# A change to a kernel

A Trainium2 kernel in raw Bass. Each change is traced through the code before it is run; then its result is given, and at the end why.

## The inputs

The reference program's inputs, by name, type and shape:

~~~text
x: float32 [6250, 128]
src: int32 [200000]
dst: int32 [200000]
edge_weight: float32 [200000]
L0_gnn_weight: float32 [3, 128, 128]
L0_gnn_w_ih: float32 [384, 128]
L0_gnn_w_hh: float32 [384, 128]
L0_gnn_b_ih: float32 [384]
L0_gnn_b_hh: float32 [384]
L1_gnn_W0: float32 [128, 128]
L1_gnn_b0: float32 [128]
L1_gnn_W1: float32 [128, 128]
L1_gnn_b1: float32 [128]
L1_gnn_W2: float32 [128, 128]
L1_gnn_b2: float32 [128]
~~~

## The kernel

This version passes the check below. Parts that the changes do not touch are left out, as marked.

~~~python
from contextlib import ExitStack
import concourse.bass as bass
from concourse import mybir
F32 = mybir.dt.float32
I32 = mybir.dt.int32
I16 = mybir.dt.int16
F16 = mybir.dt.float16
BF16 = mybir.dt.bfloat16
ALU = mybir.AluOpType
ACT = mybir.ActivationFunctionType
P = 128
N_NODES = 6250
N_EDGES = 200000
N_LAYERS = 3
EPS = 1e-5
NORM_BOUND = 12.0
TINY = 2.0 ** -100
EXPONENT = 0x7F800000
MAGNITUDE = 0x7FFFFFFF
ONE_EXP = 1 << 23
BIAS = 127
HALF_TOP = 14
TILES = -(-N_NODES // P)
NODES = TILES * P
FULL = N_NODES // P
TAIL = N_NODES - FULL * P
GROUPS = 14
GW = NODES // GROUPS
SUB = GW // 4
# ... lines 30 to 32 left out
ROW = TILES * SUB
SIZE = STRIPS * P * ROW
SLAB_TILES = [(0, 13), (13, 25), (25, 37), (37, 49)]
SLABS = len(SLAB_TILES)
SH = 13
HALF_TILES = [(0, 25), (25, 49)]
HALVES = len(HALF_TILES)
HH = 25
WIN = 2
# ... lines 42 to 44 left out
LANES = 112
GATHERS = NODES // WIN // LANES
# ... lines 47 to 56 left out
UNIT = 4
UNITS = BATCH // UNIT
WPARTS = 3
KINDS = 1 + WPARTS
SPAN = WIN * LANES
STRIP_BATCHES = SUB // WIN // BATCH
STRIPS_PER_GATHER = SPAN // SUB
BATCHES = STRIPS_PER_GATHER * STRIP_BATCHES
GATES_AT = 1
FIRST_BATCH = 1
PAIRS = GROUPS // 2
# ... lines 68 to 79 stand in the diff
    with ctx:
        def sb(name, shape, dt=F32):
            return ctx.enter_context(nc.sbuf_tensor(name, shape, dt))
        def sem(name):
            return ctx.enter_context(nc.semaphore(name))
# ... lines 85 to 92 left out
        xT = sb("xT", [P, NODES])
# ... lines 94 to 97 left out
        Y = sb("Y", [P, TILES, P])
        ring_flat = sb("ring", [P, (WIN * STRIPS_PER_GATHER + 1) * ROW])[:, :]
        ident = sb("ident", [P, P])
        aggS = [gate_buffer(0), gate_buffer(1)]
        r_t, z_t, t_t, n_t = (gate_buffer(i) for i in range(2, 6))
        w_raw = sb("w_raw", [P, N_LAYERS, P])
        gru_raw = shared[:, NODES:NODES + 6 * P].rearrange("p (k f) -> p k f", f=P)
        wT = sb("wT", [P, 9, P])
        gw = sb("gw", [P, N_LAYERS, P])
        late = sb("late", [P, 3 * P])
        wcur, w_abs, w_row = (late[:, i * P:(i + 1) * P] for i in range(3))
# ... lines 109 to 111 left out
        bg = sb("bg", [P, 3])
        bcur = sb("bcur", [P, 1])
        warm = sb("warm", [P, 1])
        eps_t = sb("eps_t", [P, 1])
        averager = sb("averager", [P, P])
        halves = averager[:, 0:6 * PT].rearrange("p (k e) -> p k e", e=6)
        moments = averager[:, 6 * PT:8 * PT].rearrange("p (k e) -> p k e", e=2)
        deviations = averager[:, 8 * PT:9 * PT]
# ... lines 120 to 125 stand in the diff
        bound = sb("bound", [P, 1])
        expo = sb("expo", [P, 1], I32)
        scale = sb("scale", [P, 1], I32)
        unscale = sb("unscale", [P, 1], I32)
# ... lines 130 to 151 left out
        earlier = sb("earlier", [EB, EB])
# ... lines 153 to 168 left out
        w_r, same, both, junk = (fallback(i) for i in range(2, 6))
        tjunk = fallback(6, F32, STRIPS - 1)
        ps = ctx.enter_context(nc.psum_tensor("ps", [P, 8, 512], F32))
# ... lines 172 to 192 left out
        s_ye1 = sem("s_ye1")
        s_keep = sem("s_keep")
        s_kept = sem("s_kept")
        s_yp = sem("s_yp")
        s_ye = sem("s_ye")
# ... lines 198 to 200 left out
        s_rz = sem("s_rz")
        s_gv = sem("s_gv")
# ... lines 203 to 216 left out
        s_sc = sem("s_sc")
        s_bnd = sem("s_bnd")
        s_yh = sem("s_yh")
# ... lines 220 to 239 left out
        s_norm0 = sem("s_norm0")
# ... lines 241 to 250 left out
        s_bmm = sem("s_bmm")
        s_bev = sem("s_bev")
# ... lines 253 to 258 stand in the diff
        s_fgv = sem("s_fgv")
        s_fn = sem("s_fn")
        s_slab_h = [sem(f"s_slab_h{i}") for i in range(2 * HALVES)]
        s_used_h = sem("s_used_h")
        s_act = sem("s_act")
# ... lines 264 to 266 left out
        GV = 5
# ... lines 268 to 280 left out
        NEAR_AT = 12
        OWN_STEPS = 3
# ... lines 283 to 290 stand in the diff
        LAST_ACT = 5
        def sc_base(l):
            return SC_FIRST + SC * (l - 1) if l else 0
        def y_base(l, per_first):
            return per_first + NC * (l - 1) if l else 0
        strip_w = ring_flat[:, 0:2 * STRIPS_PER_GATHER * ROW].rearrange("p (r b h c) -> p r b h c", r=2, h=TILES, c=SUB)
# ... lines 297 to 329 left out
        def sources_of(par):
            return edges_now[:, par, :, 0:1].rearrange("p e o -> p (e o)").bitcast(I32)
# ... lines 332 to 337 stand in the diff
        def in_units(v):
            return v.rearrange("p (q j d) -> p q d j", d=WIN, j=UNIT)
        def by_unit(v):
            return v.rearrange("p (q j d) -> p q j d", d=WIN, j=UNIT)
        Y_high = y_flat[:, 0:NODES // 2].bitcast(F16).rearrange("p (t f) -> p t f", f=P)
        Y_low = y_flat[:, NODES // 2:NODES].bitcast(F16).rearrange("p (t f) -> p t f", f=P)
# ... lines 344 to 348 left out
        def tile_cols(t, n=1):
            return slice(t * P, (t + n) * P)
        block = ctx.enter_context(nc.Block())
        @block.sync
        def _(sp):
# ... lines 354 to 403 left out
            with sp.If(fits):
# ... lines 405 to 407 left out
                def stream_counts(l, i, r, s):
                    h0, h1 = HALF_TILES[s]
                    sp.wait_ge(s_used_h, HALVES * (GROUPS * l + 2 * i + r) + s + 1)
                    sp.dma_start(ring_h[:, r, s, :, 0:h1 - h0, :].rearrange("p u h c -> p u (h c)"),
                                 strips(adj_h)[:, bass.ds(2 * PARTS * i + PARTS * r, PARTS), h0 * SUB:h1 * SUB])\
                      .then_inc(s_slab_h[HALVES * r + s], 16)
                for r in range(2):
# ... lines 415 to 422 stand in the diff
                for i in range(PAIRS):
                    for r in range(2):
                        for s in range(HALVES):
# ... lines 426 to 604 left out
        def _(pe):
# ... lines 606 to 618 left out
            def node_major(layer, w):
                for j, (c, n) in enumerate(CHUNKS):
                    pe.wait_ge(s_ye, START + NC * layer + max(j - 1, 0))
                    for k in range(n):
                        mm = pe.matmul(ps[:, 6 + j % 2, k * P:(k + 1) * P], xT[:, tile_cols(c + k)], w,
                                       start=True, stop=True)
# ... lines 625 to 635 stand in the diff
            def gates(n, par, g):
# ... lines 637 to 643 stand in the diff
                pe.matmul(ps[:, 4, 0:GW], wT[:, 2, :], aggS[par], start=True, stop=True)
                pe.matmul(ps[:, 5, 0:GW], wT[:, 5, :], xg, start=True, stop=True).then_inc(s_gate, 1)
            def gru_layers(first, layers):
                with pe.Fori(0, layers) as l:
                    n0 = l * GROUPS
                    pe.wait_ge(s_gv, START + GV * n0)
# ... lines 650 to 660 left out
            def layer_norm(which):
# ... lines 662 to 669 left out
                for g in range(GROUPS):
                    pe.wait_ge(s_sq, which * GROUPS + g + 1)
                    mm = pe.matmul(ps[:, 2, 0:GW], row_averager[:, GROUPS - 1 - g:GROUPS - 1 - g + P], group(y_flat, g),
                                   start=(g == 0), stop=(g == GROUPS - 1))
                mm.then_inc(s_var, 1)
                pe.wait_ge(s_rec, which + 1)
                for g in range(GROUPS):
                    if g >= 4:
# ... lines 678 to 688 stand in the diff
                        pe.wait_ge(s_sc, 2)
                        pe.matmul(ps[:, 6, 0:1], w_abs[:, :], x_top[:, :], start=True, stop=True).then_inc(s_bnd, 1)
# ... lines 691 to 693 left out
                    aggregate(n0 + 2 * i + 2, 0)
                    if i == 0:
                        pe.wait_ge(s_sc, 9)
# ... lines 697 to 714 stand in the diff
                                          ident[:, :])
                mm.then_inc(s_flip0, 1)
            def first_messages(lo, hi):
                for c in range(lo, hi):
                    p, part = divmod(c, 2)
                    k0, k1 = PAIR_CHUNKS[part]
                    bank = Y_BANKS[c]
                    before = [b for b in range(c) if Y_BANKS[b] == bank]
                    if before:
                        q, earlier_part = divmod(before[-1], 2)
                        pe.wait_ge(s_ye1, START + PT * q + PAIR_CHUNKS[earlier_part][1])
# ... lines 726 to 750 stand in the diff
                    pe.wait_ge(s_slab_h[HALVES * par + s], 16 * (PAIRS * l + i + 1))
                    for h in range(h0, h1):
# ... lines 753 to 760 stand in the diff
                            mm = pe.matmul(ps[:, par, 0:GW], part[:, h, :], ring_h[:, par, s, :, h - h0, :],
                                           start=(h == 0 and part is Y_high), stop=(h == TILES - 1 and part is Y_low))
                    mm.then_inc(s_used_h, 1)
            def count_group(l, i, par, fresh=False):
                pe.wait_ge(s_act, l * GROUPS + 2 * i + par + 1)
                halves_of_group(l, i, par, range(HALVES), fresh)
            def flip_out(p, c):
# ... lines 768 to 771 left out
                for k in range(k0, k1):
                    mm = pe.transpose(ps[:, 4 + c, (k - k0) * P:(k - k0 + 1) * P], xT[:, tile_cols(PT * p + k)], ident[:, :])
                mm.then_inc(s_flip1, 1)
            def count_layers():
# ... lines 776 to 782 stand in the diff
                            count_group(l, i, par)
                l = N_LAYERS - 1
# ... lines 785 to 804 left out
            def build_unit(n, buf, a):
                pe.wait_ge(s_bev, EV * (UNITS * n + a + 1))
                for w in range(a * UNIT, (a + 1) * UNIT):
                    for part in range(WPARTS):
                        for d in range(WIN):
# ... lines 810 to 816 left out
                            mm = pe.matmul(sums, hot_lo[slots, buf, w, :], rhs,
                                           start=(part == 0), stop=(part == WPARTS - 1))
                mm.then_inc(s_bmm, 1)
            def add_tiles(slot, lo, hi):
                for h in range(lo, hi):
                    mm = pe.matmul(ps[:, AGG_BANK, 0:SPAN], Y[:, h, :],
                                   strip_w[:, bass.ds(slot, 1), :, h, :].rearrange("p o b c -> p (o b) c"),
# ... lines 824 to 832 stand in the diff
                    half = ps[:, RZ_BANK, c * SPAN:(c + 1) * SPAN]
                    pe.matmul(half, wT[:, c, :], agg_span, start=True, stop=False)
                    pe.matmul(half, wT[:, 3 + c, :], xg, start=False, stop=True)
                pe.matmul(ps[:, IH_BANK, 0:SPAN], wT[:, 2, :], agg_span, start=True, stop=True)
                pe.matmul(ps[:, IH_BANK, SPAN:2 * SPAN], wT[:, 5, :], xg, start=True, stop=True).then_inc(s_fgate, 1)
# ... lines 838 to 888 left out
            pe.wait_ge(s_fev, GATHERS)
            pe.wait_ge(s_bev, EV * UNITS * (1 + BATCHES * GATHERS))
            add_tiles(0, 0, SH)
            fused_gates(GATHERS - 2)
# ... lines 893 to 908 stand in the diff
                pe.wait_ge(s_norm, GROUPS)
                with pe.Fori(0, N_LAYERS) as l:
                    n0 = (N_LAYERS + l) * GROUPS
                    pe.wait_ge(s_evac, FREE + n0)
# ... lines 913 to 921 left out
                for j, (c, n) in enumerate(CHUNKS):
# ... lines 923 to 925 left out
                    for k in range(n):
                        mm = pe.transpose(ps[:, 4 + j % 4, k * P:(k + 1) * P], xT[:, tile_cols(c + k)], ident[:, :])
                    mm.then_inc(s_outp, 1)
        @block.scalar
        def _(act):
# ... lines 931 to 934 left out
            for k, b in enumerate((b0, b1, b2)):
                act.dma_start(bg[:, k:k + 1], b.rearrange("(p o) -> p o", o=1)).then_inc(s_in, 16)
            act.wait_ge(s_const, N_CONST)
            act.activation(warm[:, :], eps_t[:, :], ACT.Sigmoid).then_inc(s_warm, 1)
            def evac(n, par):
# ... lines 940 to 952 stand in the diff
                    evac(n0, 0)
                    with act.Fori(0, GROUPS // 2 - 1) as i:
# ... lines 955 to 972 left out
            def keep_norm(p, banks):
                act.wait_ge(s_stat0, STAT * (p + 1))
                for bank, (k0, k1) in zip(banks, PAIR_CHUNKS):
                    for k in range(k0, k1):
                        act.activation(res_tile(PT * p + k), ps[:, bank, (k - k0) * P:(k - k0 + 1) * P], ACT.Identity,
                                       bias=shifts[:, k:k + 1], scale=scales[:, bass.ds(PT * p + k, 1)]).then_inc(s_norm0, 1)
            def first_highs(lo, hi):
                for c in range(lo, hi):
                    p, part = divmod(c, 2)
                    act.wait_ge(s_yp1, c + 1)
                    act.wait_ge(s_stat0, STAT * (p + 1))
                    k0, k1 = PAIR_CHUNKS[part]
                    for k in range(k0, k1):
# ... lines 986 to 993 stand in the diff
                evac(n0 + 2, 0)
                update(n0 + 1)
                with act.Fori(1, PAIRS - 1) as i:
# ... lines 997 to 999 left out
                    keep_norm(i - 1, (6, 7))
                    update(n)
# ... lines 1002 to 1019 stand in the diff
                k0, k1 = OUT_CHUNKS[c]
                act.wait_ge(s_stat1, STAT1 * p + STAT1_AT[c] + 2 * (k1 - k0))
# ... lines 1022 to 1024 left out
                for k in range(k0, min(k1, k_end)):
                    act.activation(res_tile(PT * p + k), res_tile(PT * p + k), ACT.Identity, bias=shifts[:, k:k + 1],
                                   scale=scales[:, k:k + 1]).then_inc(s_norm1, 1)
# ... lines 1028 to 1040 stand in the diff
                for par in range(2):
                    rectify(l, 0, par)
                with act.Fori(1, PAIRS - 1) as i:
# ... lines 1044 to 1057 left out
            def fused_evac(n):
                act.wait_ge(s_fagg, n + 1)
                act.wait_ge(s_fgate, START + n)
                act.activation(by_unit(agg_span), natural(ps[:, AGG_BANK, 0:SPAN]), ACT.Copy).then_inc(s_fev, 1)
            def fused_sigmoids(n):
                act.wait_ge(s_fgate, START + n + 1)
                act.wait_ge(s_fgv, START + GV * n)
                for c, to in enumerate((r_t, z_t)):
                    act.activation(to[:, 0:SPAN], ps[:, RZ_BANK, c * SPAN:(c + 1) * SPAN], ACT.Sigmoid,
                                   bias=brz[:, c:c + 1]).then_inc(s_frz, 1)
            def fused_tanh(n):
                act.wait_ge(s_fgv, START + GV * n + 2)
                act.activation(n_t[:, 0:SPAN], t_t[:, 0:SPAN], ACT.Tanh).then_inc(s_fn, 1)
# ... lines 1071 to 1108 left out
            evac_span(1, 1, 0, None)
            act.wait_ge(s_brz, 1)
# ... lines 1111 to 1127 stand in the diff
                    act.wait_ge(s_norm, g + 1)
                    act.activation(group(resT, g), group(xT, g), ACT.Copy).then_inc(s_res, 1)
# ... lines 1130 to 1145 left out
        def _(dve):
            dve.memset(Y[:, FULL, :], 0.0).then_inc(s_pad, 1)
            def take_node_major(layer):
                for j, (c, n) in enumerate(CHUNKS):
# ... lines 1150 to 1157 stand in the diff
                dve.scalar_tensor_tensor(out=t_t, in0=ps[:, 5, 0:GW], scalar=bhh[:, 2:3], in1=r_t,
                                         op0=ALU.add, op1=ALU.mult).then_inc(s_gv, 1)
# ... lines 1160 to 1165 stand in the diff
                dve.wait_ge(s_rz, START + 2 * n + 2)
# ... lines 1167 to 1172 stand in the diff
                    with dve.Fori(0, GROUPS) as g:
                        gru_group(l * GROUPS + g, g)
                dve.wait_ge(s_gv, START + GV * layers * GROUPS)
            def layer_norm(which):
                with dve.Fori(0, GROUPS) as g:
                    dve.tensor_tensor(group(xT, g), group(xT, g), group(resT, g), ALU.add).then_inc(s_sum, 1)
# ... lines 1179 to 1185 left out
                dve.reciprocal(y_flat[:, 0:GW], y_flat[:, 0:GW]).then_inc(s_rec, 1)
                for g in range(GROUPS):
                    dve.wait_ge(s_spread, which * GROUPS + g + 1)
                    dve.tensor_tensor(group(xT, g), group(xT, g), ps[:, g % 4, 0:GW], ALU.mult).then_inc(s_norm, 1)
            def one(t):
                return t.rearrange("p o f -> p (o f)")
# ... lines 1192 to 1218 stand in the diff
                dve.sem_inc(s_mark_dve, 1)
                for bank, (k0, k1) in zip(banks, PAIR_CHUNKS):
                    for k in range(k0, k1):
                        dve.bn_stats(halves[:, k, :], ps[:, bank, (k - k0) * P:(k - k0 + 1) * P]).then_inc(s_stat0, 1)
                dve.wait_ge(s_stat0, STAT * p + PT)
# ... lines 1224 to 1227 left out
                dve.reciprocal(scales[:, bass.ds(PT * p, PT)], deviations[:, :]).then_inc(s_stat0, 1)
                dve.wait_ge(s_stat0, STAT * p + 2 * PT + 1)
# ... lines 1230 to 1236 stand in the diff
                for c in range(lo, hi):
                    p, part = divmod(c, 2)
                    k0, k1 = PAIR_CHUNKS[part]
                    dve.wait_ge(s_yh, PT * p + k1)
                    for k in range(k0, k1):
                        t = PT * p + k
                        dve.scalar_tensor_tensor(out=Y_low[:, t, :], in0=ps[:, Y_BANKS[c], (k - k0) * P:(k - k0 + 1) * P],
                                                 scalar=scales[:, t:t + 1], in1=Y_high[:, t, :], op0=ALU.mult,
# ... lines 1245 to 1268 stand in the diff
                dve.wait_ge(s_flip1, 2 * p + c + 1)
                if c == 0:
                    dve.wait_ge(s_norm1, START + PT * p)
                dve.tensor_tensor(res_tile(t0, n), res_tile(t0, n), ps[:, 4 + c, 0:n * P], ALU.add).then_inc(s_add1, 1)
# ... lines 1273 to 1282 left out
                dve.wait_ge(s_stat1, done + 2 * n + 1)
                dve.scalar_tensor_tensor(out=shifts[:, k0:k1], in0=moments[:, k0:k1, 0:1].rearrange("p k o -> p (k o)"),
                                         scalar=-1.0, in1=scales[:, k0:k1], op0=ALU.mult, op1=ALU.mult).then_inc(s_stat1, 1)
# ... lines 1286 to 1301 stand in the diff
                            dve.sem_inc(s_mark, 1)
                            dve.tensor_reduce(x_tops[:, bass.ds(g, 1)], group(xT, g), mybir.AxisListType.X, ALU.max)\
# ... lines 1304 to 1353 left out
            def fused_mix(n):
                r, t = r_t[:, 0:SPAN], t_t[:, 0:SPAN]
                dve.wait_ge(s_fgate, START + n + 1)
                dve.wait_ge(s_fn, START + n)
                dve.wait_ge(s_frz, START + 2 * n + 1)
                dve.scalar_tensor_tensor(out=t, in0=ps[:, IH_BANK, SPAN:2 * SPAN], scalar=bhh[:, 2:3], in1=r,
                                         op0=ALU.add, op1=ALU.mult).then_inc(s_fgv, 1)
                dve.wait_ge(s_fgv, START + GV * n + 1)
                dve.scalar_tensor_tensor(out=t, in0=ps[:, IH_BANK, 0:SPAN], scalar=bih[:, 2:3], in1=t,
                                         op0=ALU.add, op1=ALU.add).then_inc(s_fgv, 1)
            def fused_blend(n):
                xg = xT[:, bass.ds(n * SPAN, SPAN)]
                dve.wait_ge(s_fn, START + n + 1)
                dve.tensor_tensor(xg, xg, n_t[:, 0:SPAN], ALU.subtract).then_inc(s_fgv, 1)
                dve.wait_ge(s_fgv, START + GV * n + 3)
                dve.wait_ge(s_frz, START + 2 * n + 2)
                dve.tensor_tensor(xg, xg, z_t[:, 0:SPAN], ALU.mult).then_inc(s_fgv, 1)
                dve.wait_ge(s_fgv, START + GV * n + 4)
                dve.tensor_tensor(xg, xg, n_t[:, 0:SPAN], ALU.add).then_inc(s_fgv, 1)
# ... lines 1373 to 1420 left out
            dve.wait_ge(s_key, OWN_TILES + KEY_STEPS * (GATHERS + 1))
            dve.tensor_reduce(covered[:, :], found[:, :, real],
# ... lines 1423 to 1436 stand in the diff
                for sent in s_sw:
                    dve.wait_ge(sent, 16 * (1 + GATHERS // 2))
# ... lines 1439 to 1441 left out
                with dve.Fori(0, BLOCKS) as b:
# ... lines 1443 to 1445 left out
                    done = [0]
# ... lines 1447 to 1518 left out
~~~

## The check

Each version is built for the chip and then run in the instruction-level simulator with its race detector on. The run must end, and the outputs must be finite and agree with the reference within bounds. A version can fail by a data race, a semaphore race, a deadlock, NaN or inf, wrong values, a read of memory that it has not written, or a refusal by the build. The simulator fills memory that was never written with NaN and refuses most reads of bytes that still belong to an earlier tile.

## Change 1, to the kernel above

~~~diff
--- before.py
+++ after.py
@@ -68,12 +68,14 @@
 PT = TILES // PAIRS
 PAIR_CHUNKS = [(0, 4), (4, PT)]
 OUT_CHUNKS = [(0, 3), (3, PT)]
-Y_BANKS = [0, 1, 6, 7] * 3 + [2, 3]
+Y_BANKS = [0, 1, 6, 7, 0, 1, 6, 7, 2, 3, 2, 3, 4, 5]
 EB = 125
 BLOCKS = N_EDGES // EB
 CHUNK = 4
 CHUNKS = [(c, min(CHUNK, TILES - c)) for c in range(0, TILES, CHUNK)]
 NC = len(CHUNKS)
+SECOND_BANKS = [1, 2, 3, 5] * 3 + [1]
+THIRD_BANKS = [6, 7, 0] * 3 + [6, 7, 6, 7]
 def gnn_program(nc, x, src, dst, firsts, nodes, edges, edge_weight, gnn_w, w_ih, w_hh, b_ih, b_hh,
                 W0, b0, W1, b1, W2, b2, out):
     ctx = ExitStack()
@@ -120,6 +122,7 @@
         shifts = averager[:, 9 * PT:10 * PT]
         scales = averager[:, 10 * PT:10 * PT + TILES]
         w_mean = averager[:, P - 1:P]
+        w_top = averager[:, P - 2:P - 1]
         row_averager = sb("row_averager", [P, GROUPS - 1 + P])
         x_tops = sb("x_tops", [P, GROUPS])
         x_top = sb("x_top", [P, 1])
@@ -253,6 +256,7 @@
         s_sw = [sem(f"s_sw{i}") for i in range(2 * STRIPS_PER_GATHER)]
         s_sh = [sem(f"s_sh{b}") for b in range(STRIPS_PER_GATHER)]
         s_fagg = sem("s_fagg")
+        s_half = sem("s_half")
         s_fev = sem("s_fev")
         s_fgate = sem("s_fgate")
         s_frz = sem("s_frz")
@@ -283,8 +287,8 @@
         RZ_AT, MIX_AT, TANH_AT, BLEND_AT = 2, 5, 5, 8
         START = 1
         FREE = 2
-        SC = 9
-        SC_FIRST = SC + 2
+        SC = 8
+        SC_FIRST = 11
         STAT = 2 * PT + 2
         STAT1_AT = [0, 8, 18]
         STAT1 = 18
@@ -332,6 +336,7 @@
         def psum_unit(a):
             return ps[:, 2 * a:2 * a + 2, 0:2 * TILES * UNIT].rearrange("p d (k j h) -> p d k j h", k=2, j=UNIT)
         AGG_BANK, COLUMN_BANK, RZ_BANK, IH_BANK = 4, 5, 6, 7
+        HALF_BANK = 0
         agg_span = aggS[0][:, 0:SPAN]
         def natural(v):
             return v.rearrange("p (q d j) -> p q j d", d=WIN, j=UNIT)
@@ -415,8 +420,11 @@
                     for s in range(HALVES):
                         sp.wait_ge(s_used, SLABS * (N_LAYERS - 1) * GROUPS + HALVES * r + s + 1)
                         stream_counts(0, 0, r, s)
+                for use, (s, r) in enumerate((s, r) for s in range(HALVES) for r in range(2)):
+                    sp.wait_ge(s_used_h, 2 * HALVES + use + 1)
+                    stream_counts(0, 1, r, s)
                 for l in range(N_LAYERS - 1):
-                    with sp.Fori(1 if l == 0 else 0, PAIRS) as i:
+                    with sp.Fori(2 if l == 0 else 0, PAIRS) as i:
                         for r in range(2):
                             for s in range(HALVES):
                                 stream_counts(l, i, r, s)
@@ -625,11 +633,28 @@
                     mm.then_inc(s_yp, 1)
                 pe.wait_ge(s_ye, START + NC * layer + NC)
                 pe.sem_inc(s_mark_pe, 1)
-            def aggregate(n, bank, last=True):
+            def node_chunks(layer, lo, hi, banks):
+                for j in range(lo, hi):
+                    c, n = CHUNKS[j]
+                    users = [i for i in range(j) if banks[i] == banks[j]]
+                    if users:
+                        pe.wait_ge(s_ye, START + NC * (layer - 1) + users[-1] + 1)
+                    if layer == 1:
+                        pe.wait_ge(s_fgv, START + GV * min(((c + n) * P - 1) // SPAN + 1, GATHERS))
+                    else:
+                        pe.wait_ge(s_gv, START + GV * (((c + n) * P - 1) // GW + 1))
+                    for k in range(n):
+                        mm = pe.matmul(ps[:, banks[j], k * P:(k + 1) * P], xT[:, tile_cols(c + k)], gw[:, layer, :],
+                                       start=True, stop=True)
+                    mm.then_inc(s_yp, 1)
+            def aggregate(n, bank, last=True, slabs=range(SLABS), chunks_of=None):
                 pe.wait_ge(s_evac, n + 1)
-                for s, (h0, h1) in enumerate(SLAB_TILES):
+                for s in slabs:
+                    h0, h1 = SLAB_TILES[s]
                     pe.wait_ge(s_slab[s], 16 * (n + 1))
                     for h in range(h0, h1):
+                        if chunks_of is not None and (h % CHUNK == 0 or h == h0):
+                            pe.wait_ge(s_ye, START + NC * (chunks_of - 1) + h // CHUNK + 1)
                         mm = pe.matmul(ps[:, bank, 0:GW], Y[:, h, :], ring[:, s, :, h - h0, :],
                                        start=(h == 0), stop=(last and h == TILES - 1))
                     mm.then_inc(s_used, 1)
@@ -637,7 +662,7 @@
                 xg = xT[:, bass.ds(g * GW, GW)]
                 pe.wait_ge(s_evac, FREE + n + 1)
                 pe.wait_ge(s_rz, START + 2 * n)
-                pe.wait_ge(s_gv, START + GV * n)
+                pe.wait_ge(s_gv, START + GV * (n - 1) + 2 if isinstance(n, int) else START + GV * n)
                 for bank, c in ((2, 0), (3, 1)):
                     pe.matmul(ps[:, bank, 0:GW], wT[:, c, :], aggS[par], start=True, stop=False)
                     pe.matmul(ps[:, bank, 0:GW], wT[:, 3 + c, :], xg, start=False, stop=True)
@@ -678,11 +703,28 @@
                         pe.wait_ge(s_norm, which * GROUPS + g - 3)
                     pe.matmul(ps[:, g % 4, 0:GW], ident[:, g:g + 1].to_broadcast([P, P]), y_flat[:, 0:GW],
                               start=True, stop=True).then_inc(s_spread, 1)
+            def second_gru_layer():
+                node_chunks(1, 0, 3, SECOND_BANKS)
+                fused_gates(GATHERS - 1)
+                node_chunks(1, 3, NC, SECOND_BANKS)
+                aggregate(0, 0, chunks_of=1)
+                with pe.Fori(0, PAIRS - 1) as i:
+                    aggregate(2 * i + 1, 1)
+                    gates(2 * i, 0, 2 * i)
+                    aggregate(2 * i + 2, 0)
+                    gates(2 * i + 1, 1, 2 * i + 1)
+                aggregate(GROUPS - 1, 1)
+                gates(GROUPS - 2, 0, GROUPS - 2)
             def last_gru_layer():
                 n0 = GROUPS
-                pe.wait_ge(s_gv, START + GV * n0)
-                node_major(1, gw[:, N_LAYERS - 1, :])
-                aggregate(n0, 0)
+                done = [j for j, (c, n) in enumerate(CHUNKS) if (c + n) * P <= (GROUPS - 2) * GW]
+                first = len(done)
+                node_chunks(2, 0, first, THIRD_BANKS)
+                gates(GROUPS - 1, 1, GROUPS - 1)
+                node_chunks(2, first, first + 1, THIRD_BANKS)
+                aggregate(n0, 0, slabs=range(2), chunks_of=2)
+                node_chunks(2, first + 1, NC, THIRD_BANKS)
+                aggregate(n0, 0, slabs=range(2, SLABS), chunks_of=2)
                 for i in range(PAIRS - 1):
                     aggregate(n0 + 2 * i + 1, 1)
                     if i == 0:
@@ -697,18 +739,21 @@
                         pe.transpose(ps[:, 7, 0:P], w_row[:, :], ident[:, :]).then_inc(s_bnd, 1)
                     gates(n0 + 2 * i + 1, 1, 2 * i + 1)
                 aggregate(n0 + GROUPS - 1, 1)
-                flip_sums(PAIRS - 2, (6, 7))
                 gates(n0 + GROUPS - 2, 0, GROUPS - 2)
                 first_messages(0, 4)
                 gates(n0 + GROUPS - 1, 1, GROUPS - 1)
-                first_messages(4, 8)
-                flip_sums(PAIRS - 1, (4, 5))
-                first_messages(8, 2 * PAIRS)
+                first_messages(4, 10)
+                flip_sums(PAIRS - 2, (4, 5))
             def flip_sums(p, banks):
                 pe.wait_ge(s_sum0, 2 * (p + 1))
-                pe.wait_ge(s_norm0, START + PT * p)
                 if p == 0:
                     pe.wait_ge(s_sc, SC_FIRST)
+                if p < PAIRS - 2:
+                    pe.wait_ge(s_norm0, START + PT * p)
+                elif p == PAIRS - 2:
+                    pe.wait_ge(s_gv, START + GV * (2 * GROUPS - 1) + 2)
+                else:
+                    pe.wait_ge(s_ye1, START + 4 * PT)
                 for bank, (k0, k1) in zip(banks, PAIR_CHUNKS):
                     for k in range(k0, k1):
                         mm = pe.transpose(ps[:, bank, (k - k0) * P:(k - k0 + 1) * P], xT[:, tile_cols(PT * p + k)],
@@ -726,25 +771,29 @@
                     elif bank == 1:
                         pe.wait_ge(s_evac, FREE + 2 * GROUPS)
                     elif bank >= 6:
+                        pe.wait_ge(s_norm0, START + PT * (PAIRS - 2))
+                    elif bank in (2, 3):
+                        pe.wait_ge(s_rz, START + 2 * 2 * GROUPS)
+                    elif bank in (4, 5):
                         pe.wait_ge(s_norm0, START + PT * (PAIRS - 1))
                     for k in range(k0, k1):
                         mm = pe.matmul(ps[:, bank, (k - k0) * P:(k - k0 + 1) * P], xT[:, tile_cols(PT * p + k)], wcur[:, :],
                                        start=True, stop=True)
                     mm.then_inc(s_yp1, 1)
             def messages(l):
-                pe.wait_ge(s_act, FREE + l * GROUPS)
                 pe.wait_ge(s_norm0, START + TILES)
-                pe.wait_ge(s_sc, sc_base(l) + 2)
-                pe.matmul(ps[:, 2, 0:1], w_abs[:, :], x_top[:, :], start=True, stop=True).then_inc(s_bnd, 1)
-                pe.wait_ge(s_sc, sc_base(l) + 7)
-                pe.transpose(ps[:, 3, 0:P], w_row[:, :], ident[:, :]).then_inc(s_bnd, 1)
-                pe.wait_ge(s_sc, sc_base(l) + 9)
                 for j, (c, n) in enumerate(CHUNKS):
-                    pe.wait_ge(s_ye1, START + y_base(l, TILES) + max(j - 3, 0))
+                    if j >= 6:
+                        pe.wait_ge(s_ye1, START + y_base(l, TILES) + j - 5)
+                    pe.wait_ge(s_act, FREE + (l - 1) * GROUPS + ((c + n) * P - 1) // GW + 1)
                     for k in range(n):
-                        mm = pe.matmul(ps[:, 4 + j % 4, k * P:(k + 1) * P], xT[:, tile_cols(c + k)], wcur[:, :],
-                                       start=True, stop=True)
+                        mm = pe.matmul(ps[:, 2 + j % 6, k * P:(k + 1) * P], xT[:, tile_cols(c + k)],
+                                       wT[:, 2 * N_LAYERS + l, :], start=True, stop=True)
                     mm.then_inc(s_yp1, 1)
+                    if j == 1:
+                        pe.wait_ge(s_sc, sc_base(l) + 3)
+                        pe.matmul(ps[:, 0, 0:1], w_top[:, :].to_broadcast([P, P]), x_top[:, :], start=True, stop=True)\
+                          .then_inc(s_bnd, 1)
             def halves_of_group(l, i, par, parts, fresh=False):
                 for s in parts:
                     h0, h1 = HALF_TILES[s]
@@ -753,8 +802,8 @@
                         if fresh and l == 0:
                             p, k = divmod(h, PT)
                             for c0, c1 in PAIR_CHUNKS:
-                                if k == c0:
-                                    pe.wait_ge(s_ye1, START + max(PT * p + c1, 4 * PT + 4))
+                                if k == c0 or h == h0 and c0 < k < c1:
+                                    pe.wait_ge(s_ye1, START + max(PT * p + c1, 2 * PT + PAIR_CHUNKS[par][1]))
                         elif fresh and h % CHUNK == 0:
                             pe.wait_ge(s_ye1, START + y_base(l, TILES) + h // CHUNK + 1)
                         for part in (Y_high, Y_low):
@@ -776,7 +825,15 @@
                 for l in range(N_LAYERS - 1):
                     if l:
                         messages(l)
-                    for par in range(2):
+                    else:
+                        halves_of_group(0, 0, 0, (0,), fresh=True)
+                        flip_sums(PAIRS - 1, (6, 7))
+                        first_messages(10, 12)
+                        halves_of_group(0, 0, 1, (0,), fresh=True)
+                        first_messages(12, 14)
+                        for par in range(2):
+                            halves_of_group(0, 0, par, (1,), fresh=True)
+                    for par in range(2 if l else 0):
                         count_group(l, 0, par, fresh=(par == 0))
                     with pe.Fori(1, PAIRS) as i:
                         for par in range(2):
@@ -824,9 +881,20 @@
                                    start=(h == 0), stop=(h == TILES - 1))
                     if h == TILES - 1:
                         mm.then_inc(s_fagg, 1)
+            def add_halves(slot, lo, hi):
+                for h in range(lo, hi):
+                    for r, bank in enumerate((AGG_BANK, HALF_BANK)):
+                        rows = slice(r * P // 2, (r + 1) * P // 2)
+                        mm = pe.matmul(ps[:, bank, 0:SPAN], Y[rows, h, :],
+                                       strip_w[rows, slot, :, h, :],
+                                       start=(r == 1 and h == lo), stop=(h == TILES - 1))
+                    if h == TILES - 1:
+                        mm.then_inc(s_fagg, 1)
             def fused_gates(n):
                 xg = xT[:, bass.ds(n * SPAN, SPAN)]
                 pe.wait_ge(s_fev, START + n + 1)
+                if isinstance(n, int) and n == GATHERS - 1:
+                    pe.wait_ge(s_half, 1)
                 pe.wait_ge(s_frz, START + 2 * n)
                 pe.wait_ge(s_fgv, START + GV * n)
                 for c in range(2):
@@ -893,16 +961,16 @@
             pe.wait_ge(s_cola, GATHERS + 1)
             pe.wait_ge(s_found, 1)
             pe.matmul(ps[0:1, COLUMN_BANK, 0:1], covered[:, :], ones[:, :], start=True, stop=True).then_inc(s_cov, 1)
-            add_tiles(0, SH, TILES)
+            add_halves(0, SH, TILES)
             pe.wait_ge(s_flag, 1)
             fits = pe.value_load(flag[0:1, 0:1], min_val=0, max_val=1)
-            fused_gates(GATHERS - 1)
-            pe.wait_ge(s_fgv, START + GV * GATHERS)
             with pe.If(fits):
-                gru_layers(1, 1)
+                second_gru_layer()
                 last_gru_layer()
                 count_layers()
             with pe.Else():
+                fused_gates(GATHERS - 1)
+                pe.wait_ge(s_fgv, START + GV * GATHERS)
                 pe.wait_ge(s_kept, 32)
                 gru_layers(0, N_LAYERS)
                 layer_norm(0)
@@ -940,13 +1008,23 @@
                 act.wait_ge(s_used, SLABS * (n + 2))
                 act.wait_ge(s_gate, n + 1)
                 act.activation(by_unit(aggS[par]), natural(ps[:, par, 0:GW]), ACT.Copy).then_inc(s_evac, 1)
-            def update(n):
+            def sigmoids(n):
                 act.wait_ge(s_gate, FREE + n + 1)
                 act.wait_ge(s_gv, START + GV * n)
                 act.activation(r_t, ps[:, 2, 0:GW], ACT.Sigmoid, bias=brz[:, 0:1]).then_inc(s_rz, 1)
                 act.activation(z_t, ps[:, 3, 0:GW], ACT.Sigmoid, bias=brz[:, 1:2]).then_inc(s_rz, 1)
+            def tanh(n):
                 act.wait_ge(s_gv, START + GV * n + 2)
                 act.activation(n_t, t_t, ACT.Tanh).then_inc(s_n, 1)
+            def update(n):
+                sigmoids(n)
+                tanh(n)
+            def take_chunks(layer, lo, hi, banks):
+                for j in range(lo, hi):
+                    c, n = CHUNKS[j]
+                    act.wait_ge(s_yp, NC * (layer - 1) + j + 1)
+                    act.activation(Y[:, c:c + n, :], ps[:, banks[j], 0:n * P].rearrange("p (c f) -> p c f", f=P), ACT.Copy)\
+                       .then_inc(s_ye, 1)
             def gru_layers(first, layers):
                 with act.Fori(0, layers) as l:
                     n0 = l * GROUPS
@@ -986,8 +1064,30 @@
                         t = PT * p + k
                         act.activation(Y_high[:, t, :], ps[:, Y_BANKS[c], (k - k0) * P:(k - k0 + 1) * P], ACT.Copy,
                                        scale=scales[:, t:t + 1]).then_inc(s_yh, 1)
+            def second_gru_layer():
+                take_chunks(1, 0, 3, SECOND_BANKS)
+                fused_sigmoids(GATHERS - 1)
+                take_chunks(1, 3, 4, SECOND_BANKS)
+                fused_tanh(GATHERS - 1)
+                take_chunks(1, 4, NC, SECOND_BANKS)
+                evac(0, 0)
+                with act.Fori(0, PAIRS - 1) as i:
+                    evac(2 * i + 1, 1)
+                    update(2 * i)
+                    evac(2 * i + 2, 0)
+                    update(2 * i + 1)
+                evac(GROUPS - 1, 1)
+                sigmoids(GROUPS - 2)
+                take_chunks(2, 0, 2, THIRD_BANKS)
+                tanh(GROUPS - 2)
             def last_gru_layer():
                 n0 = GROUPS
+                first = len([j for j, (c, n) in enumerate(CHUNKS) if (c + n) * P <= (GROUPS - 2) * GW])
+                take_chunks(2, 2, first, THIRD_BANKS)
+                sigmoids(GROUPS - 1)
+                take_chunks(2, first, first + 1, THIRD_BANKS)
+                tanh(GROUPS - 1)
+                take_chunks(2, first + 1, NC, THIRD_BANKS)
                 evac(n0, 0)
                 evac(n0 + 1, 1)
                 update(n0)
@@ -1002,18 +1102,26 @@
                     evac(n + 2, 0)
                     update(n + 1)
                 evac(n0 + GROUPS - 1, 1)
+                sigmoids(n0 + GROUPS - 2)
+                first_highs(0, 1)
+                tanh(n0 + GROUPS - 2)
+                first_highs(1, 4)
+                sigmoids(n0 + GROUPS - 1)
+                first_highs(4, 5)
+                tanh(n0 + GROUPS - 1)
+                first_highs(5, 10)
                 deviate(PAIRS - 2)
-                keep_norm(PAIRS - 2, (6, 7))
-                update(n0 + GROUPS - 2)
-                first_highs(0, 4)
-                update(n0 + GROUPS - 1)
-                first_highs(4, 8)
+                first_highs(10, 12)
+                keep_norm(PAIRS - 2, (4, 5))
                 deviate(PAIRS - 1)
-                first_highs(8, 2 * PAIRS)
-                keep_norm(PAIRS - 1, (4, 5))
+                first_highs(12, 14)
+                keep_norm(PAIRS - 1, (6, 7))
             def rectify(l, i, par):
                 g = 2 * i + par
-                act.wait_ge(s_used_h, HALVES * (l * GROUPS + g + 3))
+                if isinstance(i, int) and l == 0 and i == 0:
+                    act.wait_ge(s_used_h, 2 * HALVES + HALVES + 1 + par)
+                else:
+                    act.wait_ge(s_used_h, HALVES * (l * GROUPS + g + 3))
                 act.activation(by_unit(group(xT, g)), natural(ps[:, par, 0:GW]), ACT.Relu, bias=bcur[:, 0:1],
                                scale=unscale[:, 0:1].bitcast(F32)).then_inc(s_act, 1)
             def finish(p, c, k_end=PT):
@@ -1028,13 +1136,17 @@
             def count_layers():
                 for l in range(N_LAYERS):
                     if l:
+                        act.wait_ge(s_sc, sc_base(l) + 6)
                         for j, (c, n) in enumerate(CHUNKS):
                             act.wait_ge(s_yp1, y_base(l, 2 * PAIRS) + j + 1)
                             act.activation(Y_high[:, c:c + n, :],
-                                           ps[:, 4 + j % 4, 0:n * P].rearrange("p (t f) -> p t f", f=P), ACT.Copy)\
-                               .then_inc(s_yh, 1)
+                                           ps[:, 2 + j % 6, 0:n * P].rearrange("p (t f) -> p t f", f=P), ACT.Copy,
+                                           scale=scale[:, 0:1].bitcast(F32)).then_inc(s_yh, 1)
+                    else:
+                        for par in range(2):
+                            rectify(0, 0, par)
                     if l < N_LAYERS - 1:
-                        with act.Fori(0, PAIRS) as i:
+                        with act.Fori(0 if l else 1, PAIRS) as i:
                             for par in range(2):
                                 rectify(l, i, par)
                 l = N_LAYERS - 1
@@ -1111,17 +1223,19 @@
             with act.Fori(0, GATHERS // 2 - 1) as i:
                 for par in range(2):
                     evac_span(2 * i + 2 + par, par, i + 1, 2 * i + par)
-            for n in (GATHERS - 2, GATHERS - 1):
-                fused_evac(n)
-                fused_sigmoids(n)
-                fused_tanh(n)
+            fused_evac(GATHERS - 2)
+            fused_sigmoids(GATHERS - 2)
+            fused_tanh(GATHERS - 2)
+            fused_evac(GATHERS - 1)
             act.wait_ge(s_flag, 1)
             fits = act.value_load(flag[0:1, 0:1], min_val=0, max_val=1)
             with act.If(fits):
-                gru_layers(1, 1)
+                second_gru_layer()
                 last_gru_layer()
                 count_layers()
             with act.Else():
+                fused_sigmoids(GATHERS - 1)
+                fused_tanh(GATHERS - 1)
                 gru_layers(0, N_LAYERS)
                 layer_norm(0)
                 with act.Fori(0, GROUPS) as g:
@@ -1150,8 +1264,7 @@
                     dve.wait_ge(s_yp, NC * layer + j + 1)
                     dve.tensor_copy(Y[:, c:c + n, :], ps[:, 6 + j % 2, 0:n * P].rearrange("p (c f) -> p c f", f=P))\
                        .then_inc(s_ye, 1)
-            def gru_group(n, g):
-                xg = xT[:, bass.ds(g * GW, GW)]
+            def mix(n):
                 dve.wait_ge(s_gate, FREE + n + 1)
                 dve.wait_ge(s_n, START + n)
                 dve.wait_ge(s_rz, START + 2 * n + 1)
@@ -1160,6 +1273,8 @@
                 dve.wait_ge(s_gv, START + GV * n + 1)
                 dve.scalar_tensor_tensor(out=t_t, in0=ps[:, 4, 0:GW], scalar=bih[:, 2:3], in1=t_t,
                                          op0=ALU.add, op1=ALU.add).then_inc(s_gv, 1)
+            def blend(n, g):
+                xg = xT[:, bass.ds(g * GW, GW)]
                 dve.wait_ge(s_n, START + n + 1)
                 dve.tensor_tensor(xg, xg, n_t, ALU.subtract).then_inc(s_gv, 1)
                 dve.wait_ge(s_gv, START + GV * n + 3)
@@ -1167,6 +1282,9 @@
                 dve.tensor_tensor(xg, xg, z_t, ALU.mult).then_inc(s_gv, 1)
                 dve.wait_ge(s_gv, START + GV * n + 4)
                 dve.tensor_tensor(xg, xg, n_t, ALU.add).then_inc(s_gv, 1)
+            def gru_group(n, g):
+                mix(n)
+                blend(n, g)
             def gru_layers(first, layers):
                 with dve.Fori(0, layers) as l:
                     take_node_major(l)
@@ -1192,27 +1310,26 @@
             def sc_step(l, k, ins):
                 ins.then_inc(s_sc, 1)
                 dve.wait_ge(s_sc, sc_base(l) + k)
-            def find_scale(l, bank):
-                sc_step(l, 1, dve.tensor_scalar(w_abs[:, :].bitcast(I32), wT[:, 2 * N_LAYERS + l, :].bitcast(I32), MAGNITUDE,
-                                                None, ALU.bitwise_and))
-                sc_step(l, 2, dve.tensor_reduce(x_top[:, :], x_tops[:, :], mybir.AxisListType.X, ALU.max))
-                dve.wait_ge(s_bnd, 2 * l + 1)
-                sc_step(l, 3, dve.tensor_scalar(bound[:, :], ps[:, bank, 0:1], TINY, None, ALU.max))
-                sc_step(l, 4, dve.tensor_scalar(expo[:, :], bound[:, :].bitcast(I32), EXPONENT, None, ALU.bitwise_and))
-                sc_step(l, 5, dve.tensor_scalar(scale[:, :], expo[:, :], -1.0, float((2 * BIAS + HALF_TOP) * ONE_EXP),
-                                                ALU.mult, ALU.add))
-                sc_step(l, 6, dve.tensor_scalar(unscale[:, :], expo[:, :], float(-HALF_TOP * ONE_EXP), None, ALU.add))
-            def scale_weights(l):
-                sc_step(l, 7, dve.tensor_scalar(w_row[:, :], w_raw[:, l, :], scale[:, 0:1].bitcast(F32), None, ALU.mult))
+            def magnitudes(l):
+                return dve.tensor_scalar(w_abs[:, :].bitcast(I32), wT[:, 2 * N_LAYERS + l, :].bitcast(I32), MAGNITUDE,
+                                         None, ALU.bitwise_and)
+            def find_scale(l, bank, k):
+                sc_step(l, k, dve.tensor_reduce(x_top[:, :], x_tops[:, :], mybir.AxisListType.X, ALU.max))
+                dve.wait_ge(s_bnd, l + 1 + (l > 0))
+                sc_step(l, k + 1, dve.tensor_scalar(bound[:, :], ps[:, bank, 0:1], TINY, None, ALU.max))
+                sc_step(l, k + 2, dve.tensor_scalar(expo[:, :], bound[:, :].bitcast(I32), EXPONENT, None, ALU.bitwise_and))
+                sc_step(l, k + 3, dve.tensor_scalar(scale[:, :], expo[:, :], -1.0, float((2 * BIAS + HALF_TOP) * ONE_EXP),
+                                                    ALU.mult, ALU.add))
+                sc_step(l, k + 4, dve.tensor_scalar(unscale[:, :], expo[:, :], float(-HALF_TOP * ONE_EXP), None, ALU.add))
             def scale_centred_weights():
                 sc_step(0, 7, dve.tensor_reduce(w_mean[:, :], w_raw[:, 0, :], mybir.AxisListType.X, ALU.add))
                 sc_step(0, 8, dve.tensor_scalar(w_mean[:, :], w_mean[:, :], 1.0 / P, None, ALU.mult))
                 sc_step(0, 9, dve.tensor_scalar(w_row[:, :], w_raw[:, 0, :], w_mean[:, 0:1], scale[:, 0:1].bitcast(F32),
                                                 ALU.subtract, ALU.mult))
-            def take_weights(l, k, bank):
-                dve.wait_ge(s_bnd, 2 * l + 2)
-                sc_step(l, k, dve.tensor_copy(wcur[:, :], ps[:, bank, 0:P]))
-                sc_step(l, k + 1, dve.tensor_copy(bcur[:, :], bg[:, l:l + 1]))
+            def take_centred_weights(bank):
+                dve.wait_ge(s_bnd, 2)
+                sc_step(0, 10, dve.tensor_copy(wcur[:, :], ps[:, bank, 0:P]))
+                sc_step(0, 11, dve.tensor_copy(bcur[:, :], bg[:, 0:1]))
             def statistics(p, banks):
                 dve.wait_ge(s_flip0, p + 1)
                 dve.wait_ge(s_norm0, START + PT * p)
@@ -1230,7 +1347,10 @@
                 dve.scalar_tensor_tensor(out=shifts[:, :], in0=moments[:, :, 0:1].rearrange("p k o -> p (k o)"), scalar=-1.0,
                                          in1=scales[:, bass.ds(PT * p, PT)], op0=ALU.mult, op1=ALU.mult).then_inc(s_stat0, 1)
             def sum_group(n, g):
-                gru_group(n, g)
+                mix(n)
+                blend_and_sum(n, g)
+            def blend_and_sum(n, g):
+                blend(n, g)
                 dve.wait_ge(s_gv, START + GV * (n + 1))
                 dve.tensor_tensor(group(xT, g), group(xT, g), group(resT, g), ALU.add).then_inc(s_sum0, 1)
             def first_lows(lo, hi):
@@ -1245,24 +1365,29 @@
                                                  op1=ALU.subtract).then_inc(s_ye1, 1)
             def last_gru_layer():
                 n0 = GROUPS
-                take_node_major(1)
                 dve.wait_ge(s_kept, 16)
-                find_scale(0, 6)
+                sc_step(0, 1, magnitudes(0))
+                find_scale(0, 6, 2)
                 scale_centred_weights()
                 sum_group(n0, 0)
-                take_weights(0, 10, 7)
+                take_centred_weights(7)
                 sum_group(n0 + 1, 1)
                 with dve.Fori(1, PAIRS - 1) as i:
                     statistics(i - 1, (6, 7))
                     for par in range(2):
                         sum_group(n0 + 2 * i + par, 2 * i + par)
-                statistics(PAIRS - 2, (6, 7))
-                sum_group(n0 + GROUPS - 2, GROUPS - 2)
-                first_lows(0, 4)
-                sum_group(n0 + GROUPS - 1, GROUPS - 1)
-                first_lows(4, 8)
-                statistics(PAIRS - 1, (4, 5))
-                first_lows(8, 2 * PAIRS)
+                mix(n0 + GROUPS - 2)
+                first_lows(0, 1)
+                blend_and_sum(n0 + GROUPS - 2, GROUPS - 2)
+                first_lows(1, 4)
+                mix(n0 + GROUPS - 1)
+                first_lows(4, 5)
+                blend_and_sum(n0 + GROUPS - 1, GROUPS - 1)
+                first_lows(5, 10)
+                statistics(PAIRS - 2, (4, 5))
+                first_lows(10, 12)
+                statistics(PAIRS - 1, (6, 7))
+                first_lows(12, 14)
             def finish(p, c):
                 k0, k1 = OUT_CHUNKS[c]
                 n, t0, done = k1 - k0, PT * p + k0, STAT1 * p + STAT1_AT[c]
@@ -1286,16 +1411,18 @@
             def count_layers():
                 for l in range(N_LAYERS):
                     if l:
+                        sc_step(l, 1, magnitudes(l))
+                        sc_step(l, 2, dve.tensor_reduce(w_top[:, :], w_abs[:, :], mybir.AxisListType.X, ALU.max))
                         dve.wait_ge(s_act, FREE + l * GROUPS)
                         dve.wait_ge(s_tops, l * GROUPS)
-                        find_scale(l, 2)
-                        scale_weights(l)
-                        take_weights(l, 8, 3)
+                        find_scale(l, 0, 3)
+                        sc_step(l, 8, dve.tensor_copy(bcur[:, :], bg[:, l:l + 1]))
                         for j, (c, n) in enumerate(CHUNKS):
                             dve.wait_ge(s_yh, y_base(l, TILES) + j + 1)
-                            dve.tensor_tensor(Y_low[:, c:c + n, :],
-                                              ps[:, 4 + j % 4, 0:n * P].rearrange("p (t f) -> p t f", f=P),
-                                              Y_high[:, c:c + n, :], ALU.subtract).then_inc(s_ye1, 1)
+                            dve.scalar_tensor_tensor(out=Y_low[:, c:c + n, :],
+                                                     in0=ps[:, 2 + j % 6, 0:n * P].rearrange("p (t f) -> p t f", f=P),
+                                                     scalar=scale[:, 0:1].bitcast(F32), in1=Y_high[:, c:c + n, :],
+                                                     op0=ALU.mult, op1=ALU.subtract).then_inc(s_ye1, 1)
                     if l < N_LAYERS - 1:
                         with dve.Fori(0, GROUPS) as g:
                             dve.wait_ge(s_act, FREE + l * GROUPS + g + 1)
@@ -1423,14 +1550,20 @@
                               mybir.AxisListType.XY, ALU.add).then_inc(s_found, 1)
             dve.wait_ge(s_cov, 1)
             dve.tensor_scalar(flag[:, :], ps[0:1, COLUMN_BANK, 0:1], float(N_EDGES), None, ALU.is_equal).then_inc(s_flag, 1)
-            for n in (GATHERS - 2, GATHERS - 1):
-                fused_mix(n)
-                fused_blend(n)
+            fused_mix(GATHERS - 2)
+            fused_blend(GATHERS - 2)
+            dve.wait_ge(s_fev, START + GATHERS)
+            dve.tensor_tensor(by_unit(agg_span), by_unit(agg_span), natural(ps[:, HALF_BANK, 0:SPAN]), ALU.add)\
+               .then_inc(s_half, 1)
+            fused_mix(GATHERS - 1)
+            fused_blend(GATHERS - 1)
             dve.wait_ge(s_fgv, START + GV * GATHERS)
             dve.wait_ge(s_flag, 1)
             fits = dve.value_load(flag[0:1, 0:1], min_val=0, max_val=1)
             with dve.If(fits):
-                gru_layers(1, 1)
+                with dve.Fori(0, GROUPS) as g:
+                    gru_group(g, g)
+                dve.wait_ge(s_gv, START + GV * GROUPS)
                 last_gru_layer()
                 count_layers()
             with dve.Else():
~~~

### Trace

**Step 1. Hunks in order.**
- Constants: Y_BANKS reassigned; SECOND_BANKS and THIRD_BANKS added (13 entries each).
- `w_top` = averager column 126; semaphore `s_half`; SC=8, SC_FIRST=11; HALF_BANK=0.
- SP: count slabs for pair 1 are streamed in (s, r) order; the loop starts at 2.
- PE: `node_chunks`; `aggregate` gains `slabs` and `chunks_of`; the `gates` wait on s_gv is loosened for an integer n; `second_gru_layer`; `last_gru_layer`, `flip_sums`, `first_messages`, `messages` and `halves_of_group` are reordered; `add_halves` uses banks 4 and 0; the `fused_gates(27)` call moves into the branches.
- ACT: `sigmoids`/`tanh` are split, `take_chunks` is added, `rectify` waits change, layer scales move to the evacuation.
- DVE: `mix`/`blend` are split, the scale steps are renumbered, the half sum is added, and `take_node_major` goes from the fits path.

**Step 2. Sizes.** NODES=6272, GW=448, SUB=112, SPAN=224, GATHERS=28, PT=7, NC=13. Averager scalars end at column 70+49=119, so column 126 is free. `w_top` is written by DVE (step 2 of layer l) before PE reads it behind `sc_base(l) + 3`.

**Step 3. `add_halves`.** Rows 0:64 continue bank 4 without start; rows 64:128 go to bank 0 with start at h=13. Different row tiles go to different banks, which respects the Trainium skill's PSUM rule that different row tiles may not access one bank at the same time. Were banks 0 to 3 free of count units? PE waited `s_bev` for all units before. The s_fagg increment sits on the later matmul, and the tensor engine page gives matmuls in-order completion. DVE adds bank 0 into agg_span after `s_fev >= START + GATHERS`. Both views have shape (q, j, d), and only one input is from PSUM. `fused_gates(27)` waits `s_half`, so bank 0 is also safe for the later `aggregate(0, 0)`.

**Step 4. Second layer chunks.** Banks are 1,2,3,5 repeated, then 1. Bank 5 held the coverage sum, and PE passed `s_flag` first. Chunk 4 (bank 1) waits s_ye START+1, which is chunk 0 taken. Chunk 12 waits s_fgv START+5·28. ACT overwrites Y only after s_yp, which follows `add_halves` on PE. `aggregate(0,0,chunks_of=1)` waits per chunk up to START+13, so every chunk bank is taken before gates(0) writes 2 to 5. Bank 0 is not in this list, so the write at h=0 meets no chunk reader.

**Step 5. Loosened gates.** gates(12) waits s_gv 1+5·11+2=58. Banks 5 and 4 are read by the two increments of mix(11); banks 2 and 3 are guarded by s_rz. The group columns were untouched in this layer. That closes on the two mix increments.

**Step 6. Third layer chunks.** `first` counts chunks ending at or below tile 42, so first=10. THIRD_BANKS by index: 0:6, 1:7, 2:0, 3:6, 4:7, 5:0, 6:6, 7:7, 8:0, 9:6, 10:7, 11:6, 12:7. Chunk 2 enters bank 0 after gates(12), which waited `s_evac` FREE+13, so evac(12) has read it. Chunk 5 waits for chunk 2, chunk 8 for chunk 5 (START+13+6), chunk 9 for chunk 6 (START+13+7).

PE then issues gates(13) and chunk 10. Chunk 10's last user of bank 7 is chunk 7, so its wait is s_ye ≥ START+13+8. That covers chunks 0 to 7 only. Its s_gv wait is START+5·13, satisfied by blend(12), which depends on tanh(12). ACT runs tanh(12) before `take_chunks(2, 2, first, THIRD_BANKS)`, so this does not cover chunk 8 either.

**Step 7. What guards bank 0 before `aggregate(n0, 0, slabs=range(2), chunks_of=2)`?** n=14. `pe.wait_ge(s_evac, n + 1)` is 15 = FREE+13, again evac(12). The slab wait is on a load by SP. At h=0 the new wait is `START + NC * (chunks_of - 1) + h // CHUNK + 1` = START+13+1, chunk 0 only. The next instruction is a matmul with `start=(h == 0)` into `ps[:, 0, 0:448]`.
ACT's read of chunk 8 is `ps[:, banks[j], 0:n * P]` = bank 0, columns 0:512, and increments s_ye to START+13+9. No PE wait reaches that value before the write. Slabs 0 and 1 end at h=24, chunk 6, so they never ask for it.

**Step 8. Other paths for that order.** gates(13) waits `s_evac` FREE+14 (evac(13), earlier than take_chunks(2,...) on ACT), s_rz START+26 (sigmoids(12), also earlier), and s_gv START+5·12+2. sigmoids(13) follows the take of chunk 8, but PE waits on its s_rz only in gates(14). mix(13) needs sigmoids(13), yet chunk 10 does not need mix(13); chunk 11 does (s_gv 71), and comes after the two slabs. So no edge exists. The gates(13) matmuls usually give ACT time, but the order rests on timing, not on a semaphore.

**Step 9. First-message banks.** c=4 uses bank 0 and c=5 bank 1. `max(PT * p + c1, 2 * PT + PAIR_CHUNKS[par][1])` gives 18 and 21, covering exactly their lows. c=8,9 in banks 2,3 wait s_rz for all sigmoids; c=12,13 in 4,5 wait for keep_norm(5). flip_sums(6) in banks 6,7 waits s_ye1 START+28, all of c=0..7.

**Step 10. Count slabs.** SP's waits for pair 1 are 5,6,7,8, and PE uses pair 0 in the same (s, r) order. Pair 2 begins at 9 = 4+4+1. rectify(0,0,par) waits 7+par, the second half of each. The numbers agree.

**Step 11. Scale steps.** Layer 0 runs 1 to 11; later layers run 1 to 8: magnitudes, w_top, x_top, bound, expo, scale, unscale, bias. ACT waits step 6, the scale. s_bnd is 1,2 then 3 and 4, matching `l + 1 + (l > 0)`. Message bank 0 is written only after DVE saw every s_act. Chunk banks 2 to 7 rotate by six, and j≥6 waits for lows j−6. No cyclic wait appears.

**Step 12. Weighing.** Most of the handoffs close. One does not: ACT's evacuation of chunk 8 from bank 0 and PE's first matmul of `aggregate(14, 0)` into bank 0 have no chain between them. It is met in the fits path, between layers two and three. If it bit, it would be a bank conflict or wrong Y tiles. The forecast is that the race detector reports an unordered PSUM read and write; the remaining doubt is whether its timing lets the pair through.

Verdict before the run: it fails with a data race (chance of passing: 21 in 100).

### Result

The version failed with a data race.

~~~text
PsumBankConflict: PSUM bank conflict (core 0): PE WRITE(ps) and the earlier Activation READ(ps) both use PSUM bank 0, partitions 0-31, and nothing orders them: the earlier instruction is Activation instruction #1823 and engine PE is only synchronized with Activation instructions through #1822.
Prior Instruction I-10059 : ACT Activation wait:S[s_yp]>=22 out=[dt.float32@Y_set+4096:[[6272, 128], [1, 512]]] in=[dt.float32@ps_set:[[4096, 128], [1, 512]], 0, 1, 0] func=ActivationFunctionType.Copy  update:S[s_ye]++1
Current Instruction I-4677 :  PE Matmult wait:S[s_ye]>=15 out=[dt.float32@ps_set:[[4096, 128], [1, 448]]] in=[dt.float32@ring_set:[[27440, 128], [1456, 4], [1, 112]], dt.float32@Y_set:[[6272, 128], [1, 128]]] start_tensor_calc=True stop_tensor_calc=False tile_size=(128, 128) tile_position=(0, 0) 
~~~

## Trying a fix

Step 7 already found this fault. In the message, ACT's wait `s_yp` >= 22 = 13+8+1 marks the take of chunk 8 from bank 0; PE's wait `s_ye` >= 15 = START+13+1 covers chunk 0 only. A repair must make PE wait for that take, whose count is START+13+9 = 23, before the aggregate's first write.

~~~diff
--- before.py
+++ after.py
@@ -723,4 +723,5 @@
                 gates(GROUPS - 1, 1, GROUPS - 1)
                 node_chunks(2, first, first + 1, THIRD_BANKS)
+                pe.wait_ge(s_ye, START + NC + max(j for j in range(first + 1) if THIRD_BANKS[j] == 0) + 1)
                 aggregate(n0, 0, slabs=range(2), chunks_of=2)
                 node_chunks(2, first + 1, NC, THIRD_BANKS)
~~~

The wait evaluates to 1+13+8+1 = 23, so ACT's last bank 0 read precedes PE's matmul. It cannot deadlock: ACT takes chunks 2 to 9 before `sigmoids(13)`, and PE has issued all of them by then. Chunks 11 and 12 use banks 6 and 7, so bank 0 stays free. The remaining risk is a second fault in the reordered first messages or count layers, which this run never reached; their printed counts agree when recounted. Chance of passing: 80 in 100.

The patched version passed the check.

The run confirms the cure: with the added wait the reported conflict is gone, and the check met no second fault in the first messages or count layers that the forecast feared. The patched version was not run on a chip. It adds no needless order and keeps the change; it gives up only PE's freedom to open `aggregate(n0, 0)` before chunk 8 leaves bank 0. The try's "must" is too strong, since a direct wait is not the only repair. Issuing chunk 11 before the first two slabs would also carry the order, because its `s_gv` wait of 71 follows `sigmoids(13)`, which ACT runs after the take of chunk 8.

## Why change 1 failed

The deciding rule is the one on the Trainium skill's PSUM page: two engines on one bank and quadrant need an order between them. Before the change `node_major` used only banks 6 and 7 and ended with a wait for every chunk, START + NC * layer + NC, so `aggregate(n0, 0)` met no pending copy.

The fault can matter on a chip. The page gives `PSUM_COLLISION` and wrong data for overlapping accesses, and a write that lands first replaces chunk 8's product in columns 0 to 447. Whether the two would overlap on a chip was not tried.

The trace in hindsight. The forecast was right, and by the real cause. Step 7 decided it, and steps 6 and 8 closed the indirect paths; their 22, 66 and 71 recount correctly. Step 10 lists only the new waits 5, 6, 7, 8; `stream_counts` then adds its own, 5, 7, 6, 8, so the second load really waits for 7, which is stricter and harmless. Step 12's remaining doubt, whether timing would let the pair through the detector, is settled: it reported the missing order. The handoffs closed in steps 3, 4, 5, 9, 10 and 11 stand unchanged in the patched version, whose check found no fault there; that pass says nothing of the chip.

To carry over. When PSUM banks rotate among chunks and one is then handed to an accumulation, check that the first write is ordered, by a wait or by a chain of waits, after the last read of that bank by another engine, and not merely after the evacuation of the chunk whose data the matmul reads.
